# Edge convolution with residual and normalisation over 32 graphs, in pairs

A Trainium2 kernel in raw Bass, and a series of changes to it. Each change is traced through the code, then its result is given.

The kernel takes 32 graphs of 256 nodes as 16 pairs, with many buffers double-buffered by `side`. For each pair the vector engine builds masks, degrees and ranks, the tensor engine transposes, sorts and projects through PSUM banks, the scalar engine copies banks to SBUF, and gpsimd subtracts to split values into high, middle and low parts. Neighbour terms are gathered in units of one or more slots into three `ring` banks, added on the vector engine, projected, unsorted and normalised, while the next pair is prepared. Most orders between engines and within one are counted semaphore waits that grow with the pair, through `pair.n` or `pair.half`. A second path, `general`, sits under `eng.If(needed > 0)` for graphs whose degrees exceed the slots in `CAPS`.

## The inputs

The reference program's inputs, by name, type and shape:

~~~text
x: float32 [32, 256, 64]
adj: float32 [32, 256, 256]
L0_gnn_W1: float32 [128, 192]
L0_gnn_b1: float32 [192]
L0_gnn_W2: float32 [192, 64]
L0_gnn_b2: float32 [64]
~~~

## The kernel

This version passes the check below. Parts that the changes do not touch are left out, as marked.

~~~python
from contextlib import ExitStack
import numpy as np
import concourse.bass as bass
from concourse import mybir
ALU = mybir.AluOpType
ACT = mybir.ActivationFunctionType
F32 = mybir.dt.float32
BF16 = mybir.dt.bfloat16
F16 = mybir.dt.float16
I32 = mybir.dt.int32
AX = mybir.AxisListType
GRAPHS, N, F, H, O = 32, 256, 64, 192, 64
EPS = 1e-5
P = 128
NT = N // P
PAIRS = GRAPHS // 2
HT = H - P
TILES = 2 * NT
MARK = 2 * N
SMALL, NSMALL = 16, 8
CAPS = [256, 256, 256, 224, 184, 128, 88, 48, 48] + [SMALL] * NSMALL
START = [sum(CAPS[:s]) for s in range(len(CAPS))]
COLS = sum(CAPS)
BIG_SLOTS = len(CAPS) - NSMALL
def slots_given(rank):
    return sum(c > rank for c in CAPS)
UNITS = [
    ("main", 0, 1, [(0, 1)]),
    ("tail", 0, 2, [(0, 2)]),
    ("main", 1, 2, [(1, 1)]),
    ("tail", 2, 4, [(2, 1), (3, 1)]),
    ("main", 2, 3, [(2, 1)]),
    ("tail", 4, 7, [(4, 1), (5, 1), (6, 1)]),
# ... lines 34 to 39 left out
NU = len(UNITS)
BANKS = 3
def unit_cols(unit):
    _, s0, s1, _ = UNITS[unit]
    return START[s0], sum(CAPS[s0:s1])
def adds_of(unit):
    return sum(1 if s0 >= BIG_SLOTS else n for s0, n in UNITS[unit][3])
SHIFTS = [len(u[3]) for u in UNITS]
SHIFTS_BEFORE = [sum(SHIFTS[:u]) for u in range(NU + 1)]
ADDS_BEFORE = [sum(adds_of(i) for i in range(u)) for u in range(NU + 1)]
NSHIFT, NADD = SHIFTS_BEFORE[NU], ADDS_BEFORE[NU]
NHOT = BIG_SLOTS + 1
CONSTS = {}
def constants():
    p = np.arange(P)[:, None]
    node = np.arange(TILES * P)[None, :] % N
    parts = dict(
# ... lines 57 to 62 left out
        small_marks=np.broadcast_to(
            np.repeat(MARK + BIG_SLOTS + np.arange(NSMALL), SMALL)[None, :], (P, NSMALL * SMALL)),
        marks=np.broadcast_to(MARK + np.arange(N)[None, :], (P, N)),
        eps=np.full((P, 1), EPS),
# ... lines 67 to 81 left out
    def next(self):
        return Pair(self.i, self.offset + 1, self.general)
    def prev(self):
        return Pair(self.i, self.offset - 1, self.general)
def wait(eng, sem, value):
    if isinstance(value, int) and value <= 0:
        return
    eng.wait_ge(sem, value)
def build(nc, x, xT, adj, w1, b1, w2, b2, consts, out):
# ... lines 91 to 94 left out
    with ExitStack() as ctx:
        def sb(name, shape, dt=F32):
            return ctx.enter_context(nc.sbuf_tensor(name, shape, dt))
        def bank(name):
            return ctx.enter_context(nc.psum_tensor(name, [P, 512], F32))
        def sem(name):
            return ctx.enter_context(nc.semaphore(name))
# ... lines 102 to 156 left out
        NTMP = 3
# ... lines 158 to 167 left out
        o_sb = both("o_sb", [P, TILES, O])
        bx0, bx1, bx2, bx3 = (bank(f"bx{i}") for i in range(4))
        by = bank("by")
        ring = [bank(f"ring{i}") for i in range(BANKS)]
        consts_loaded, weights_loaded = sem("consts_loaded"), sem("weights_loaded")
        consts_ready, weights_ready = sem("consts_ready"), sem("weights_ready")
        adj_loaded = [sem(f"adj_loaded{s}") for s in range(2)]
        x_loaded = [sem(f"x_loaded{s}") for s in range(2)]
# ... lines 176 to 184 left out
        slots_ready = sem("slots_ready")
        slots_copied = sem("slots_copied")
        excess_ready = sem("excess_ready")
        excess_copied = sem("excess_copied")
        over_ready = sem("over_ready")
        over_added = sem("over_added")
        deg_row_ready = sem("deg_row_ready")
        xh_ready, xr_ready = sem("xh_ready"), sem("xr_ready")
        xm_ready, xl_ready = sem("xm_ready"), sem("xl_ready")
        xs_ready, xs_copied = sem("xs_ready"), sem("xs_copied")
        u_ready, u_copied = sem("u_ready"), sem("u_copied")
        v_ready, vh_ready = sem("v_ready"), sem("vh_ready")
        vr_ready, vm_ready, vl_ready = sem("vr_ready"), sem("vm_ready"), sem("vl_ready")
# ... lines 198 to 202 left out
        added = sem("added")
        permT_ready, permT_copied = sem("permT_ready"), sem("permT_copied")
        y_ready, y_copied = sem("y_ready"), sem("y_copied")
        z_ready, z_added = sem("z_ready"), sem("z_added")
        stats_ready, moments_ready = sem("stats_ready"), sem("moments_ready")
        std_ready, rstd_ready = sem("std_ready"), sem("rstd_ready")
        normed = sem("normed")
        over_all = sem("over_all")
        general_hot, general_gathered = sem("general_hot"), sem("general_gathered")
        general_step = sem("general_step")
        general_summed = sem("general_summed")
        block = ctx.enter_context(nc.Block())
        def general_loop(eng, body, after=None):
            wait(eng, over_all, 1)
            needed = eng.value_load(over_int[0:1, 0:1], min_val=0, max_val=GRAPHS * N * N)
            with eng.If(needed > 0):
                with eng.Fori(0, PAIRS // 2) as i:
                    for side in range(2):
                        pair = Pair(i, side, general=True)
                        wait(eng, normed, pair.n)
                        body(pair)
                if after:
                    after()
        @block.sync
        def _(eng):
            eng.dma_start(cst[:, :], consts[:, :]).then_inc(consts_loaded, 16)
            def load_adj(pair):
                if not pair.general:
                    wait(eng, masks_ready, pair.n - 1)
                eng.dma_start(adj_sb[pair.side][:, :, :], adj_v[pair.data]).then_inc(adj_loaded[pair.side], 16)
            def load_xT(pair):
                if not pair.general:
                    wait(eng, v_ready, 2 * (pair.n - 1))
                eng.dma_start(xT_sb[pair.side][:, :], xT_v[pair.data]).then_inc(xT_loaded[pair.side], 16)
            def load_x(pair):
                if not pair.general:
                    wait(eng, z_added, pair.n - 1)
                eng.dma_start(x_sb[pair.side][:, :, :], x_v[pair.data]).then_inc(x_loaded[pair.side], 16)
            def store(pair):
                wait(eng, normed, pair.n + 1)
                eng.dma_start(out_v[pair.data], o_sb[pair.side][:, :, :]).then_inc(stored[pair.side], 16)
            def body(pair, first=False, ahead=2):
                if ahead == 2:
                    load_adj(pair.next().next())
                    load_xT(pair.next().next())
                if ahead >= 1:
                    load_x(pair.next())
                if not first:
                    store(pair.prev())
            load_adj(Pair(0, 0))
            load_x(Pair(0, 0))
            eng.dma_start(w1a[:, :], w1[0:F, :]).then_inc(weights_loaded, 16)
            eng.dma_start(w1b[:, :], w1[F:2 * F, :]).then_inc(weights_loaded, 16)
            for half in range(2):
                rows = slice(half * HT, half * HT + HT)
                eng.dma_start(b1t[rows, :], b1[P:H].rearrange("(h one) -> h one", one=1)).then_inc(weights_loaded, 16)
                eng.dma_start(w2t[rows, half, :], w2[P:H, :]).then_inc(weights_loaded, 16)
            eng.dma_start(b1m[:, :], b1[0:P].rearrange("(h one) -> h one", one=1)).then_inc(weights_loaded, 16)
            eng.dma_start(w2m[:, :], w2[0:P, :]).then_inc(weights_loaded, 16)
            eng.dma_start(b2r[:, :], b2.rearrange("(one o) -> one o", one=1)).then_inc(weights_loaded, 16)
            load_xT(Pair(0, 0))
            load_adj(Pair(0, 1))
            load_xT(Pair(0, 1))
            body(Pair(0, 0), first=True)
            body(Pair(0, 1))
            with eng.Fori(1, (PAIRS - 2) // 2) as i:
                body(Pair(i, 0))
                body(Pair(i, 1))
            body(Pair(0, PAIRS - 2), ahead=1)
            body(Pair(0, PAIRS - 1), ahead=0)
            store(Pair(0, PAIRS - 1))
            for side in range(2):
                wait(eng, stored[side], 16 * (PAIRS // 2))
            def general(pair):
                load_adj(pair)
                load_xT(pair)
                load_x(pair)
                store(pair)
            def all_stored():
                for side in range(2):
                    wait(eng, stored[side], 16 * PAIRS)
            general_loop(eng, general, all_stored)
        @block.gpsimd
        def _(eng):
            def split_x(pair):
                wait(eng, xh_ready, pair.n + 1)
                wait(eng, xm_ready, pair.n)
                eng.tensor_tensor(xr[:, :, :], x_sb[pair.side][:, :, :], xh[:, :, :],
                                  ALU.subtract).then_inc(xr_ready, 1)
                wait(eng, xm_ready, pair.n + 1)
                wait(eng, xr_ready, pair.n + 1)
                eng.tensor_tensor(xl[:, :, :], xr[:, :, :], xm[:, :, :], ALU.subtract).then_inc(xl_ready, 1)
            def row_of_degrees(pair):
                wait(eng, excess_copied, pair.n + 1)
                wait(eng, y_ready, pair.n - 1)
                if pair.general:
                    eng.tensor_tensor(deg_row[pair.side][:, :], excess[:, :],
                                      ones[0:1, 0:1].to_broadcast([1, 2 * N]), ALU.mult).then_inc(deg_row_ready, 1)
                    return
                eng.tensor_tensor(deg_row[pair.side][:, :], excess[:, :], neg_given[0:1, :],
                                  ALU.subtract).then_inc(deg_row_ready, 1)
                wait(eng, over_ready, pair.n + 1)
                wait(eng, over_added, pair.n + 1)
                eng.tensor_tensor(over_sum[:, :], over_sum[:, :], over[:, :], ALU.add).then_inc(over_added, 1)
            def split_v(pair, g):
                wait(eng, vm_ready, 2 * pair.n + g + 1)
                if not pair.general:
                    wait(eng, gathered, NU * (pair.n - 1))
                c = slice(g * NT, g * NT + NT)
                eng.tensor_tensor(vl[pair.side][:, c, :], vr[:, c, :], vm[pair.side][:, c, :],
                                  ALU.subtract).then_inc(vl_ready, 1)
            def prepare(pair):
                split_x(pair)
                row_of_degrees(pair)
                split_v(pair, 0)
                split_v(pair, 1)
            wait(eng, consts_ready, 7)
            prepare(Pair(0, 0))
            prepare(Pair(0, 1))
            with eng.Fori(1, PAIRS // 2) as i:
                prepare(Pair(i, 0))
                prepare(Pair(i, 1))
            wait(eng, over_added, PAIRS + 1)
            eng.tensor_copy(over_int[:, :], over_sum[:, :]).then_inc(over_all, 1)
            general_loop(eng, prepare)
        @block.scalar
        def _(eng):
# ... lines 330 to 333 left out
            wait(eng, weights_loaded, 16 * 9)
            eng.mul(w1n[:, :], w1b[:, :], -1.0).then_inc(weights_ready, 1)
            def high_x(pair):
                wait(eng, x_loaded[pair.side], 16 * (pair.half + 1))
                wait(eng, xs_ready, pair.n)
                eng.copy(xh[:, :, :], x_sb[pair.side][:, :, :]).then_inc(xh_ready, 1)
# ... lines 340 to 342 left out
            def copy_maskT(pair):
                for g, b in enumerate((bx1, bx2)):
                    wait(eng, maskT_ready, 2 * pair.n + g + 1)
                    wait(eng, slots_ready, 2 * (pair.n - 1) + g + 1)
                    eng.copy(maskT[:, g * NT:g * NT + NT, :].rearrange("p t r -> p (t r)"),
                             b[:, :]).then_inc(maskT_copied, 1)
            def copy_slots(pair):
                if not pair.general:
                    wait(eng, hot_ready, NHOT * pair.n)
                for g, b in enumerate((bx0, bx1)):
                    wait(eng, slots_ready, 2 * pair.n + g + 1)
                    eng.copy(slotT[:, g * NT:g * NT + NT, :].rearrange("p t r -> p (t r)"),
                             b[:, :]).then_inc(slots_copied, 1)
            def copy_excess(pair):
                wait(eng, excess_ready, pair.n + 1)
                wait(eng, deg_row_ready, pair.n)
                eng.copy(excess[:, :], bx3[0:1, :]).then_inc(excess_copied, 1)
                if not pair.general:
                    wait(eng, excess_copied, pair.n + 1)
                    wait(eng, over_added, pair.n + 1)
                    eng.activation(excess_junk[:, :], excess[:, :], ACT.Relu,
                                   accum_out=over[:, :]).then_inc(over_ready, 1)
            def copy_xs(pair):
                wait(eng, xs_ready, pair.n + 1)
                wait(eng, u_ready, 2 * pair.n)
                eng.copy(xs[:, :], bx2[0:F, :]).then_inc(xs_copied, 1)
            def copy_u(pair):
                if not pair.general:
                    wait(eng, shifted, NSHIFT * (pair.n - 1))
                wait(eng, u_ready, 2 * pair.n + 1)
                eng.activation(um[pair.side][:, :, :].rearrange("p g r -> p (g r)"), bx0[:, :], ACT.Identity,
                               bias=b1m[:, 0:1]).then_inc(u_copied, 1)
                wait(eng, u_ready, 2 * pair.n + 2)
                eng.activation(ut[pair.side][:, :], bx1[:, 0:N], ACT.Identity,
                               bias=b1t[:, 0:1]).then_inc(u_copied, 1)
            def high_v(pair, g):
                wait(eng, v_ready, 2 * pair.n + g + 1)
                if not pair.general:
                    wait(eng, gathered, NU * (pair.n - 1))
                b = (bx2, bx1)[g]
                eng.copy(vh[pair.side][:, g * NT:g * NT + NT, :].rearrange("p t h -> p (t h)"),
                         b[:, 0:NT * H]).then_inc(vh_ready, 1)
            def middle_v(pair, g):
                wait(eng, vr_ready, 2 * pair.n + g + 1)
                eng.copy(vm[pair.side][:, g * NT:g * NT + NT, :],
                         vr[:, g * NT:g * NT + NT, :]).then_inc(vm_ready, 1)
            def copy_permT(pair):
                wait(eng, permT_ready, pair.n + 1)
                wait(eng, z_ready, pair.n)
                eng.copy(permT[:, :, :].rearrange("p t n -> p (t n)"), bx3[:, :].bitcast(BF16)).then_inc(permT_copied, 1)
            def copy_y(pair):
                wait(eng, y_ready, pair.n + 1)
                wait(eng, z_ready, pair.n)
                eng.copy(y_sb[:, :, :].rearrange("p t o -> p (t o)"), by[:, 0:TILES * O]).then_inc(y_copied, 1)
            def deviation(pair):
                wait(eng, moments_ready, 5 * (pair.n + 1))
                wait(eng, rstd_ready, pair.n)
                eng.activation(std[:, :], spread[:, :], ACT.Sqrt, scale=1.0 / O,
                               bias=const("eps")).then_inc(std_ready, 1)
            def body(pair, prepare=True, finish=True):
                if prepare:
                    new = pair.next()
                if finish:
                    old = pair.prev()
                    copy_permT(old)
                    copy_y(old)
                if prepare:
                    high_x(new)
                    middle_x(new)
                    copy_maskT(new)
                if finish:
                    deviation(old)
                if prepare:
                    copy_excess(new)
                    copy_slots(new)
                    copy_xs(new)
                    copy_u(new)
                    high_v(new, 0)
                    high_v(new, 1)
                    middle_v(new, 0)
                    middle_v(new, 1)
            body(Pair(0, -1), finish=False)
            body(Pair(0, 0), finish=False)
            body(Pair(0, 1))
            with eng.Fori(1, PAIRS // 2 - 1) as i:
                body(Pair(i, 0))
                body(Pair(i, 1))
            body(Pair(0, PAIRS - 2))
            body(Pair(0, PAIRS - 1), prepare=False)
            body(Pair(0, PAIRS), prepare=False)
            def general(pair):
                body(pair.prev(), finish=False)
                body(pair.next(), prepare=False)
            general_loop(eng, general)
        @block.tensor
        def _(eng):
            wait(eng, consts_ready, 7)
            wait(eng, weights_ready, 4)
            def keys(pair):
                wait(eng, degrees_ready, 2 * (pair.n + 1))
                wait(eng, u_copied, 2 * pair.n)
                for c in range(TILES):
                    eng.matmul(bx0[:, c * P:c * P + P], deg16[pair.side][:, c:c + 1].to_broadcast([P, P]),
                               ident[:, :], start=True, stop=False)
                    last = eng.matmul(bx0[:, c * P:c * P + P], ones[0:1, :], tie_row[0:1, c * P:c * P + P],
                                      start=False, stop=True)
                last.then_inc(keys_ready, 1)
            def turn_masks(pair):
                wait(eng, perm_ready, pair.n + 1)
                wait(eng, vr_ready, 2 * pair.n)
                for g, b in enumerate((bx1, bx2)):
                    for k in range(NT):
                        for t in range(NT):
# ... lines 456 to 458 left out
            def excesses(pair):
# ... lines 460 to 463 left out
                for g in range(2):
# ... lines 465 to 469 left out
                    if not pair.general:
                        last = eng.matmul(bx3[:, g * N:g * N + N], ones[0:1, :], neg_given[0:1, g * N:g * N + N],
                                          start=False, stop=True)
                last.then_inc(excess_ready, 1)
            def number_slots(pair):
                for g, b in enumerate((bx0, bx1)):
                    wait(eng, maskT_copied, 2 * pair.n + g + 1)
                    eng.matmul(b[:, 0:N], before[:, :], maskT[:, g * NT, :], start=True, stop=True)
                    eng.matmul(b[:, N:2 * N], ones[:, :], maskT[:, g * NT, :], start=True, stop=False)
                    eng.matmul(b[:, N:2 * N], before[:, :], maskT[:, g * NT + 1, :], start=False,
                               stop=True).then_inc(slots_ready, 1)
            def sort_x(pair):
                wait(eng, xl_ready, pair.n + 1)
                wait(eng, maskT_copied, 2 * pair.n + 2)
                steps = [(t, part) for t in range(NT) for part in (xh, xm, xl)]
                for g in range(2):
                    for s, (t, part) in enumerate(steps):
                        last = eng.matmul(bx2[0:F, g * N:g * N + N], part[:, g * NT + t, :],
                                          perm[pair.side][:, g * NT + t, :], start=(s == 0),
                                          stop=(s == len(steps) - 1))
                last.then_inc(xs_ready, 1)
            def hidden_u(pair):
                wait(eng, xs_copied, pair.n + 1)
                wait(eng, slots_copied, 2 * pair.n + 2)
                eng.matmul(bx0[:, :], w1ab[:, 0:P], xs[:, :], start=True, stop=True).then_inc(u_ready, 1)
                for g in range(2):
                    last = eng.matmul(bx1[g * HT:g * HT + HT, 0:N], w1ab[:, P:H], xs[:, g * N:g * N + N],
                                      start=True, stop=True, skip_group_check=True)
                last.then_inc(u_ready, 1)
            def hidden_v(pair, g):
                wait(eng, xT_loaded[pair.side], 16 * (pair.half + 1))
                if g == 1:
                    wait(eng, u_copied, 2 * pair.n + 2)
                b = (bx2, bx1)[g]
                for t in range(NT):
                    last = eng.matmul(b[:, t * H:t * H + H], xT_sb[pair.side][:, (g * NT + t) * P:(g * NT + t + 1) * P],
                                      w1n[0:F, :], start=True, stop=True)
                last.then_inc(v_ready, 1)
            def turn_perm(pair, next_started=True):
                wait(eng, perm_ready, pair.n + 1)
                wait(eng, sums_started, 3 * (pair.n + (2 if next_started else 1)))
                wait(eng, excess_copied, pair.n + (2 if next_started else 1))
                to = bx3[:, :].bitcast(BF16)
                for g in range(2):
                    for r in range(NT):
                        for t in range(NT):
                            at = (g * NT + r) * N + t * P
                            last = eng.transpose(to[:, at:at + P], perm[pair.side][:, g * NT + t, r * P:r * P + P],
                                                 ident[:, :])
                last.then_inc(permT_ready, 1)
            def project(pair):
                if pair.general:
                    wait(eng, general_summed, pair.data + 1)
                else:
                    wait(eng, added, NADD * (pair.n + 1))
                wait(eng, deg_row_ready, pair.n + 1)
                wait(eng, z_added, pair.n)
                for g in range(2):
                    for r in range(NT):
                        to = by[:, (g * NT + r) * O:(g * NT + r + 1) * O]
                        cols = slice(r * P, r * P + P)
                        eng.matmul(to, sm[pair.side][:, g, cols], w2m[:, :], start=True, stop=False)
                        eng.matmul(to, st[pair.side][:, cols], w2t[:, g, :], start=False, stop=False)
                        last = eng.matmul(to, deg_row[pair.side][0:1, g * N + r * P:g * N + r * P + P], b2r[:, :],
                                          start=False, stop=True)
                last.then_inc(y_ready, 1)
            def unsort_y(pair):
                wait(eng, y_copied, pair.n + 1)
                wait(eng, permT_copied, pair.n + 1)
                for g in range(2):
                    for t in range(NT):
                        at = TILES * O + (g * NT + t) * O
                        for r in range(NT):
                            last = eng.matmul(by[:, at:at + O], permT[:, g * NT + r, t * P:t * P + P],
                                              y_sb[:, g * NT + r, :], start=(r == 0), stop=(r == NT - 1))
                last.then_inc(z_ready, 1)
            def gather_into(side, b, tile, selection, n):
                steps = [(k, part) for k in range(NT) for part in (vh, vm, vl)]
                if tile == "main":
                    for g in range(2):
                        for s, (k, part) in enumerate(steps):
                            last = eng.matmul(b[:, g * n:g * n + n], part[side][:, g * NT + k, 0:P],
                                              selection(g * NT + k), start=(s == 0), stop=(s == len(steps) - 1))
                else:
                    for s, (k, part) in enumerate(steps):
                        for g in range(2):
                            last = eng.matmul(b[g * HT:g * HT + HT, 0:n], part[side][:, g * NT + k, P:H],
                                              selection(g * NT + k), start=(s == 0), stop=(s == len(steps) - 1),
                                              skip_group_check=True)
                return last
            def gather(pair, unit):
                tile, s0, s1, _ = UNITS[unit]
                c0, n = unit_cols(unit)
                if unit == 0:
                    wait(eng, vl_ready, 2 * (pair.n + 1))
                wait(eng, hot_ready, NHOT * pair.n + min(s1, NHOT))
                if unit >= BANKS:
                    wait(eng, shifted, NSHIFT * pair.n + SHIFTS_BEFORE[unit - BANKS + 1])
                else:
                    before_it = max(u for u in range(NU) if u % BANKS == unit)
                    wait(eng, shifted, NSHIFT * (pair.n - 1) + SHIFTS_BEFORE[before_it + 1])
                b = ring[unit % BANKS]
                gather_into(pair.side, b, tile, lambda c: hot[pair.side][:, c, c0:c0 + n], n).then_inc(gathered, 1)
            def prepare_all(pair):
                keys(pair)
                turn_masks(pair)
                excesses(pair)
                number_slots(pair)
                sort_x(pair)
                hidden_u(pair)
                hidden_v(pair, 0)
                hidden_v(pair, 1)
            def body(pair, prepare=True, finish=True):
                new = pair.next()
                old = pair.prev()
                gather(pair, 0)
                gather(pair, 1)
                if finish:
                    turn_perm(old)
                    project(old)
                if prepare:
                    keys(new)
                gather(pair, 2)
                gather(pair, 3)
                if finish:
                    unsort_y(old)
                if prepare:
                    turn_masks(new)
                    excesses(new)
                gather(pair, 4)
                if prepare:
                    number_slots(new)
                    sort_x(new)
                gather(pair, 5)
                if prepare:
                    hidden_u(new)
                    hidden_v(new, 0)
                gather(pair, 6)
                if prepare:
                    hidden_v(new, 1)
                for unit in range(7, NU):
                    gather(pair, unit)
            prepare_all(Pair(0, 0))
            body(Pair(0, 0), finish=False)
            body(Pair(0, 1))
            with eng.Fori(1, PAIRS // 2 - 1) as i:
                body(Pair(i, 0))
                body(Pair(i, 1))
            body(Pair(0, PAIRS - 2))
            body(Pair(0, PAIRS - 1), prepare=False)
            last_pair = Pair(0, PAIRS - 1)
            turn_perm(last_pair, next_started=False)
            project(last_pair)
            unsort_y(last_pair)
            def general(pair):
                prepare_all(pair)
                with eng.Fori(0, N) as s:
                    wait(eng, vl_ready, 2 * (pair.n + 1))
                    wait(eng, general_hot, pair.data * N + s + 1)
                    gather_into(pair.side, ring[0], "main", lambda c: hot[0][:, c, 0:N], N)
                    gather_into(pair.side, ring[1], "tail", lambda c: hot[0][:, c, 0:N], N
                                ).then_inc(general_gathered, 1)
                turn_perm(pair, next_started=False)
                project(pair)
                unsort_y(pair)
            general_loop(eng, general)
        @block.vector
        def _(eng):
            eng.memset(over_sum[:, :], 0.0).then_inc(over_added, 1)
            for half in range(2):
                other = slice((1 - half) * HT, (2 - half) * HT)
                eng.memset(w2t[other, half, :], 0.0).then_inc(weights_ready, 1)
            eng.memset(ones[:, :], 1.0).then_inc(consts_ready, 1)
            wait(eng, weights_loaded, 16 * 9)
            eng.tensor_tensor(w1ab[:, :], w1a[:, :], w1b[:, :], ALU.add).then_inc(weights_ready, 1)
            wait(eng, consts_ready, 7)
            def masks(pair):
                wait(eng, adj_loaded[pair.side], 16 * (pair.half + 1))
                wait(eng, excess_ready, pair.n - 1)
                for c in range(TILES):
                    last = eng.tensor_scalar(mask[pair.side][:, c, :], adj_sb[pair.side][:, c, :], 0.0, None,
                                             ALU.is_gt, ALU.add, accum_out=deg[pair.side][:, c:c + 1])
                last.then_inc(masks_ready, 1)
                wait(eng, masks_ready, pair.n + 1)
# ... lines 654 to 656 left out
            def ranks(pair):
                wait(eng, keys_ready, pair.n + 1)
                for c in range(TILES):
                    g = c // NT
                    last = eng.tensor_scalar(junk[:, c, :], bx0[:, g * N:g * N + N], key[:, c:c + 1], None,
                                             ALU.is_gt, ALU.add, accum_out=rank[:, c:c + 1])
                last.then_inc(ranks_ready, 1)
# ... lines 664 to 669 left out
            def start_sums(pair):
                wait(eng, u_copied, 2 * (pair.n + 1))
                wait(eng, excess_ready, pair.n + 1)
                wait(eng, y_ready, pair.n - 1)
# ... lines 674 to 681 left out
                for g in range(2):
                    rows = slice(g * HT, g * HT + HT)
                    eng.scalar_tensor_tensor(out=st[side][rows, :], in0=ut[side][rows, :], scalar=0.0,
                                             in1=bx3[rows, g * N:g * N + N], op0=ALU.max,
                                             op1=ALU.mult).then_inc(sums_started, 1)
            def rest_v(pair, g):
                wait(eng, vh_ready, 2 * pair.n + g + 1)
                wait(eng, vl_ready, 2 * pair.n)
                c = slice(g * NT, g * NT + NT)
                eng.tensor_tensor(vr[:, c, :].rearrange("p t h -> p (t h)"), (bx2, bx1)[g][:, 0:NT * H],
                                  vh[pair.side][:, c, :].rearrange("p t h -> p (t h)"),
                                  ALU.subtract).then_inc(vr_ready, 1)
            def selections(pair, first, last):
                if first == 0:
                    wait(eng, slots_copied, 2 * (pair.n + 1))
                    wait(eng, gathered, NU * (pair.n - 1))
                side = pair.side
# ... lines 699 to 733 left out
            def add(pair, unit):
                tile = UNITS[unit][0]
                side = pair.side
                sums = sm[side] if tile == "main" else st[side]
                t = tmp[unit % NTMP]
                wait(eng, shifted, NSHIFT * pair.n + SHIFTS_BEFORE[unit + 1])
                if unit == 0:
                    wait(eng, sums_started, 3 * (pair.n + 1))
                done = ADDS_BEFORE[unit]
                for first, slots in UNITS[unit][3]:
                    cap = CAPS[first]
                    v = views(pair, unit, (first, slots), t)
                    if first < BIG_SLOTS:
                        for s in range(slots):
                            to = sums[:, :, 0:cap] if tile == "main" else sums[:, 0:cap]
                            wait(eng, added, NADD * pair.n + done)
                            eng.scalar_tensor_tensor(out=to, in0=v[:, :, s, :] if tile == "main" else v[:, s, :],
                                                     scalar=0.0, in1=to, op0=ALU.max,
                                                     op1=ALU.add).then_inc(added, 1)
                            done += 1
                        continue
                    k = 1 if tile == "main" else 0
                    eng.tensor_scalar(v, v, 0.0, None, ALU.max).then_inc(clamped, 1)
                    wait(eng, clamped, 2 * pair.n + k + 1)
                    if tile == "main":
                        part, to = small_sum[:, :, :], sums[:, :, 0:SMALL]
                        turned = v.rearrange("p g s r -> p g r s")
                    else:
                        part, to = small_sum[:, 0, :], sums[:, 0:SMALL]
                        turned = v.rearrange("p s r -> p r s")
                    eng.tensor_reduce(part, turned, AX.X, ALU.add).then_inc(reduced, 1)
                    wait(eng, reduced, 2 * pair.n + k + 1)
                    wait(eng, added, NADD * pair.n + done)
                    eng.tensor_tensor(to, to, part, ALU.add).then_inc(added, 1)
                    done += 1
            def normalise(pair):
                side = pair.side
                wait(eng, z_ready, pair.n + 1)
                zf = z[:, :, :].rearrange("p t o -> p (t o)")
                eng.tensor_tensor(zf, by[:, TILES * O:2 * TILES * O],
                                  x_sb[side][:, :, :].rearrange("p t f -> p (t f)"), ALU.add).then_inc(z_added, 1)
                wait(eng, z_added, pair.n + 1)
                for c in range(TILES):
                    eng.bn_stats(stats[:, c, :], z[:, c, :]).then_inc(stats_ready, 1)
                wait(eng, stats_ready, TILES * (pair.n + 1))
                eng.tensor_tensor(apart[:, :], stats[:, :, 1], stats[:, :, 4], ALU.subtract).then_inc(moments_ready, 1)
                eng.tensor_tensor(within[:, :], stats[:, :, 2], stats[:, :, 5], ALU.add).then_inc(moments_ready, 1)
                wait(eng, moments_ready, 5 * pair.n + 1)
                eng.scalar_tensor_tensor(out=mean[:, :], in0=apart[:, :], scalar=-0.5, in1=stats[:, :, 1],
                                         op0=ALU.mult, op1=ALU.add).then_inc(moments_ready, 1)
                eng.scalar_tensor_tensor(out=across[:, :], in0=apart[:, :], scalar=O / 4.0, in1=apart[:, :],
                                         op0=ALU.mult, op1=ALU.mult).then_inc(moments_ready, 1)
                wait(eng, moments_ready, 5 * pair.n + 4)
                eng.tensor_tensor(spread[:, :], within[:, :], across[:, :], ALU.add).then_inc(moments_ready, 1)
            def scale(pair):
                side = pair.side
                wait(eng, std_ready, pair.n + 1)
                eng.reciprocal(rstd[:, :], std[:, :]).then_inc(rstd_ready, 1)
                wait(eng, rstd_ready, pair.n + 1)
                wait(eng, stored[side], 16 * pair.half)
                for c in range(TILES):
                    last = eng.tensor_scalar(o_sb[side][:, c, :], z[:, c, :], mean[:, c:c + 1], rstd[:, c:c + 1],
                                             ALU.subtract, ALU.mult)
                last.then_inc(normed, 1)
            def prepare_all(pair):
                masks(pair)
                ranks(pair)
                start_sums(pair)
                rest_v(pair, 0)
                rest_v(pair, 1)
                if not pair.general:
                    selections(pair, 0, NHOT)
            def body(pair, prepare=True, finish=True):
                new = pair.next()
                old = pair.prev()
                shift(pair, 0)
                if prepare:
                    masks(new)
                shift(pair, 1)
                add(pair, 0)
                shift(pair, 2)
                if prepare:
                    ranks(new)
                add(pair, 1)
                shift(pair, 3)
                add(pair, 2)
                shift(pair, 4)
                add(pair, 3)
                if finish:
                    normalise(old)
                shift(pair, 5)
                add(pair, 4)
                if finish:
                    scale(old)
                shift(pair, 6)
                add(pair, 5)
                if prepare:
                    start_sums(new)
                    rest_v(new, 0)
                shift(pair, 7)
                add(pair, 6)
                if prepare:
                    rest_v(new, 1)
                    selections(new, 0, 1)
                shift(pair, 8)
                add(pair, 7)
                if prepare:
                    selections(new, 1, 3)
                shift(pair, 9)
                add(pair, 8)
                if prepare:
                    selections(new, 3, 5)
                shift(pair, 10)
                add(pair, 9)
                if prepare:
                    selections(new, 5, NHOT)
                add(pair, 10)
            prepare_all(Pair(0, 0))
            body(Pair(0, 0), finish=False)
            body(Pair(0, 1))
            with eng.Fori(1, PAIRS // 2 - 1) as i:
                body(Pair(i, 0))
                body(Pair(i, 1))
            body(Pair(0, PAIRS - 2))
            body(Pair(0, PAIRS - 1), prepare=False)
            normalise(Pair(0, PAIRS - 1))
            scale(Pair(0, PAIRS - 1))
            GENERAL_STEPS = 8
            def general(pair):
                side = pair.side
                prepare_all(pair)
                with eng.Fori(0, N) as s:
                    wait(eng, slots_copied, 2 * (pair.n + 1))
                    wait(eng, sums_started, 3 * (pair.n + 1))
                    number = pair.data * N + s
                    step = 0
                    def then(instruction):
                        nonlocal step
                        step += 1
                        instruction.then_inc(general_step, 1)
                        wait(eng, general_step, number * GENERAL_STEPS + step)
                    mark = const("marks")[:, bass.ds(s, 1)]
                    slot = const("iota")[:, bass.ds(s, 1)]
                    eng.tensor_scalar(hot[0][:, :, 0:N], slotT[:, :, :], mark, None,
                                      ALU.is_equal).then_inc(general_hot, 1)
                    wait(eng, general_gathered, number + 1)
                    then(eng.tensor_tensor(tmp[0][:, :], ring[0][:, :],
                                           um[side][:, :, :].rearrange("p g r -> p (g r)"), ALU.add))
                    then(eng.scalar_tensor_tensor(out=tmp[0][:, :], in0=bx3[:, :], scalar=slot, in1=tmp[0][:, :],
                                                  op0=ALU.is_gt, op1=ALU.mult))
                    sf = sm[side][:, :, :].rearrange("p g r -> p (g r)")
                    then(eng.scalar_tensor_tensor(out=sf, in0=tmp[0][:, :], scalar=0.0, in1=sf,
                                                  op0=ALU.max, op1=ALU.add))
                    then(eng.tensor_tensor(tmp[1][:, 0:N], ring[1][:, 0:N], ut[side][:, :], ALU.add))
                    for g in range(2):
                        rows = slice(g * HT, g * HT + HT)
                        then(eng.scalar_tensor_tensor(out=tmp[1][rows, 0:N], in0=bx3[rows, g * N:g * N + N],
                                                      scalar=slot[rows, :], in1=tmp[1][rows, 0:N],
                                                      op0=ALU.is_gt, op1=ALU.mult))
                    then(eng.scalar_tensor_tensor(out=st[side][:, :], in0=tmp[1][:, 0:N], scalar=0.0,
                                                  in1=st[side][:, :], op0=ALU.max, op1=ALU.add))
                    then(eng.tensor_copy(junk[:, 0, 0:1], rank[:, 0:1]))
                eng.tensor_copy(junk[:, 0, 0:1], rank[:, 0:1]).then_inc(general_summed, 1)
                normalise(pair)
                scale(pair)
            general_loop(eng, general)
def kernel(**inputs):
    import concourse.bacc as bacc
    from concourse.bass_utils import run_bass_kernel_spmd
    nc = bacc.Bacc("TRN2", target_bir_lowering=False, num_devices=1)
# ... lines 904 to 914 left out
    args = [nc.dram_tensor(name, a.shape, mybir.dt.from_np(a.dtype), kind="ExternalInput").ap()
            for name, a in arrays.items()]
    out = nc.dram_tensor("out", (GRAPHS, N, F), F32, kind="ExternalOutput").ap()
# ... lines 918 to 920 left out
~~~

## The check

Each version is built for the chip and then run in the instruction-level simulator with its race detector on. The run must end, and the outputs must be finite and agree with the reference within bounds. A version can fail by a data race (a PSUM bank conflict among them), a semaphore race, a deadlock, NaN or inf, wrong values, a read of memory that it has not written, or a refusal by the build. The simulator fills memory that was never written with NaN and refuses most reads of bytes that still belong to an earlier tile.

## Change 1, to the kernel above

~~~diff
--- before.py
+++ after.py
@@ -212,6 +212,12 @@
         general_step = sem("general_step")
         general_summed = sem("general_summed")
         block = ctx.enter_context(nc.Block())
+        def pair_loop(eng, body):
+            body(Pair(0, 0))
+            with eng.Fori(0, (PAIRS - 2) // 2) as i:
+                body(Pair(i, 1))
+                body(Pair(i, 2))
+            body(Pair(0, PAIRS - 1))
         def general_loop(eng, body, after=None):
             wait(eng, over_all, 1)
             needed = eng.value_load(over_int[0:1, 0:1], min_val=0, max_val=GRAPHS * N * N)
@@ -284,6 +290,10 @@
             general_loop(eng, general, all_stored)
         @block.gpsimd
         def _(eng):
+            eng.memset(over_sum[:, :], 0.0).then_inc(over_added, 1)
+            for half in range(2):
+                other = slice((1 - half) * HT, (2 - half) * HT)
+                eng.memset(w2t[other, half, :], 0.0).then_inc(weights_ready, 1)
             def split_x(pair):
                 wait(eng, xh_ready, pair.n + 1)
                 wait(eng, xm_ready, pair.n)
@@ -423,11 +433,9 @@
                     middle_v(new, 1)
             body(Pair(0, -1), finish=False)
             body(Pair(0, 0), finish=False)
-            body(Pair(0, 1))
-            with eng.Fori(1, PAIRS // 2 - 1) as i:
-                body(Pair(i, 0))
+            with eng.Fori(0, (PAIRS - 2) // 2) as i:
                 body(Pair(i, 1))
-            body(Pair(0, PAIRS - 2))
+                body(Pair(i, 2))
             body(Pair(0, PAIRS - 1), prepare=False)
             body(Pair(0, PAIRS), prepare=False)
             def general(pair):
@@ -490,8 +498,9 @@
                 last.then_inc(xs_ready, 1)
             def hidden_u(pair):
                 wait(eng, xs_copied, pair.n + 1)
+                wait(eng, slots_copied, 2 * pair.n + 1)
+                eng.matmul(bx0[:, :], w1ab[:, 0:P], xs[:, :], start=True, stop=True).then_inc(u_ready, 1)
                 wait(eng, slots_copied, 2 * pair.n + 2)
-                eng.matmul(bx0[:, :], w1ab[:, 0:P], xs[:, :], start=True, stop=True).then_inc(u_ready, 1)
                 for g in range(2):
                     last = eng.matmul(bx1[g * HT:g * HT + HT, 0:N], w1ab[:, P:H], xs[:, g * N:g * N + N],
                                       start=True, stop=True, skip_group_check=True)
@@ -611,11 +620,9 @@
                     gather(pair, unit)
             prepare_all(Pair(0, 0))
             body(Pair(0, 0), finish=False)
-            body(Pair(0, 1))
-            with eng.Fori(1, PAIRS // 2 - 1) as i:
-                body(Pair(i, 0))
+            with eng.Fori(0, (PAIRS - 2) // 2) as i:
                 body(Pair(i, 1))
-            body(Pair(0, PAIRS - 2))
+                body(Pair(i, 2))
             body(Pair(0, PAIRS - 1), prepare=False)
             last_pair = Pair(0, PAIRS - 1)
             turn_perm(last_pair, next_started=False)
@@ -635,10 +642,6 @@
             general_loop(eng, general)
         @block.vector
         def _(eng):
-            eng.memset(over_sum[:, :], 0.0).then_inc(over_added, 1)
-            for half in range(2):
-                other = slice((1 - half) * HT, (2 - half) * HT)
-                eng.memset(w2t[other, half, :], 0.0).then_inc(weights_ready, 1)
             eng.memset(ones[:, :], 1.0).then_inc(consts_ready, 1)
             wait(eng, weights_loaded, 16 * 9)
             eng.tensor_tensor(w1ab[:, :], w1a[:, :], w1b[:, :], ALU.add).then_inc(weights_ready, 1)
@@ -850,11 +853,9 @@
                 add(pair, 10)
             prepare_all(Pair(0, 0))
             body(Pair(0, 0), finish=False)
-            body(Pair(0, 1))
-            with eng.Fori(1, PAIRS // 2 - 1) as i:
-                body(Pair(i, 0))
+            with eng.Fori(0, (PAIRS - 2) // 2) as i:
                 body(Pair(i, 1))
-            body(Pair(0, PAIRS - 2))
+                body(Pair(i, 2))
             body(Pair(0, PAIRS - 1), prepare=False)
             normalise(Pair(0, PAIRS - 1))
             scale(Pair(0, PAIRS - 1))
~~~

The `over_sum` and `w2t` memsets move from vector to gpsimd, the pair loops are regrouped, an uncalled `pair_loop` is added, and `hidden_u` splits its `slots_copied` wait. Two things are to be checked: whether `slots_copied` at `2 * pair.n + 1` covers every earlier read of `bx0`, and whether `over_added` and `weights_ready` still order the memsets before all uses of `over_sum` and `w2t`.

`number_slots` fills `bx0` for g = 0 and `bx1` for g = 1, and `copy_slots` reads them in that order, adding 1 to `slots_copied` after each. Older readers of `bx0` had to be done before `number_slots` overwrote it. Count `2 * pair.n + 1` therefore frees `bx0`, and `bx1` keeps its wait at `+ 2`.

`weights_ready` still receives two memsets, `w1n` and `w1ab`, four against the wait for 4. The first addition to `over_sum` waits for `over_added` 1, which only the memset supplies. Both places hold.

The gpsimd queue breaks against itself. For `half` 0 it clears `w2t` on partitions 64 to 127, and for pair 0 it then awaits only `consts_ready` and `xh_ready` before writing `xr` on all 128. The memset raises `weights_ready`, which gpsimd never awaits. The Trainium skill's GPSIMD page says consecutive Pool instructions are no barrier between cores. Core k serves partitions 16k to 16k + 15 of every instruction. Counted from the instruction's first partition, partitions 64 to 79 fall to core 0 in the memset, which starts at 64, and to core 4 in the write of `xr`, which starts at 0, so two cores can write one partition group at once.

Verdict: it fails with a data race.

Result: the version failed with a data race.

~~~text
RaceCondition: Serialization hazard (Pool instruction with Q7 core 0 writing SBUF partitions 64-79 then Pool instruction with Q7 core 4 writing SBUF partitions 64-79): the earlier instruction is Pool instruction #6 and engine Pool is only synchronized with Pool instructions through #4 when the current instruction issues; two Q7 cores both reading, or both writing, the same 16 SBUF partitions at the same time can corrupt data and hang the Pool engine (seen on trn2 hardware). Make the Pool engine wait for the earlier instruction's completion before it issues the current one.
Earlier instruction:
I-230 :  PL Memset out=[dt.float32@w2t_set+8192:[[128, 64], [1, 64]]] mode=Const constant=0  update:S[weights_ready]++1
Current instruction:
[cut]
~~~

## Change 2, to the kernel above

~~~diff
--- before.py
+++ after.py
@@ -212,6 +212,12 @@
         general_step = sem("general_step")
         general_summed = sem("general_summed")
         block = ctx.enter_context(nc.Block())
+        def pair_loop(eng, body):
+            body(Pair(0, 0))
+            with eng.Fori(0, (PAIRS - 2) // 2) as i:
+                body(Pair(i, 1))
+                body(Pair(i, 2))
+            body(Pair(0, PAIRS - 1))
         def general_loop(eng, body, after=None):
             wait(eng, over_all, 1)
             needed = eng.value_load(over_int[0:1, 0:1], min_val=0, max_val=GRAPHS * N * N)
@@ -379,7 +385,7 @@
                 wait(eng, v_ready, 2 * pair.n + g + 1)
                 if not pair.general:
                     wait(eng, gathered, NU * (pair.n - 1))
-                b = (bx2, bx1)[g]
+                b = (bx1, bx2)[g]
                 eng.copy(vh[pair.side][:, g * NT:g * NT + NT, :].rearrange("p t h -> p (t h)"),
                          b[:, 0:NT * H]).then_inc(vh_ready, 1)
             def middle_v(pair, g):
@@ -423,11 +429,9 @@
                     middle_v(new, 1)
             body(Pair(0, -1), finish=False)
             body(Pair(0, 0), finish=False)
-            body(Pair(0, 1))
-            with eng.Fori(1, PAIRS // 2 - 1) as i:
-                body(Pair(i, 0))
+            with eng.Fori(0, (PAIRS - 2) // 2) as i:
                 body(Pair(i, 1))
-            body(Pair(0, PAIRS - 2))
+                body(Pair(i, 2))
             body(Pair(0, PAIRS - 1), prepare=False)
             body(Pair(0, PAIRS), prepare=False)
             def general(pair):
@@ -437,7 +441,7 @@
         @block.tensor
         def _(eng):
             wait(eng, consts_ready, 7)
-            wait(eng, weights_ready, 4)
+            wait(eng, weights_ready, 2)
             def keys(pair):
                 wait(eng, degrees_ready, 2 * (pair.n + 1))
                 wait(eng, u_copied, 2 * pair.n)
@@ -482,11 +486,11 @@
                 wait(eng, xl_ready, pair.n + 1)
                 wait(eng, maskT_copied, 2 * pair.n + 2)
                 steps = [(t, part) for t in range(NT) for part in (xh, xm, xl)]
-                for g in range(2):
-                    for s, (t, part) in enumerate(steps):
-                        last = eng.matmul(bx2[0:F, g * N:g * N + N], part[:, g * NT + t, :],
+                for s, (t, part) in enumerate(steps):
+                    for g in range(2):
+                        last = eng.matmul(bx2[g * F:g * F + F, 0:N], part[:, g * NT + t, :],
                                           perm[pair.side][:, g * NT + t, :], start=(s == 0),
-                                          stop=(s == len(steps) - 1))
+                                          stop=(s == len(steps) - 1), skip_group_check=True)
                 last.then_inc(xs_ready, 1)
             def hidden_u(pair):
                 wait(eng, xs_copied, pair.n + 1)
@@ -611,11 +615,9 @@
                     gather(pair, unit)
             prepare_all(Pair(0, 0))
             body(Pair(0, 0), finish=False)
-            body(Pair(0, 1))
-            with eng.Fori(1, PAIRS // 2 - 1) as i:
-                body(Pair(i, 0))
+            with eng.Fori(0, (PAIRS - 2) // 2) as i:
                 body(Pair(i, 1))
-            body(Pair(0, PAIRS - 2))
+                body(Pair(i, 2))
             body(Pair(0, PAIRS - 1), prepare=False)
             last_pair = Pair(0, PAIRS - 1)
             turn_perm(last_pair, next_started=False)
@@ -850,11 +852,9 @@
                 add(pair, 10)
             prepare_all(Pair(0, 0))
             body(Pair(0, 0), finish=False)
-            body(Pair(0, 1))
-            with eng.Fori(1, PAIRS // 2 - 1) as i:
-                body(Pair(i, 0))
+            with eng.Fori(0, (PAIRS - 2) // 2) as i:
                 body(Pair(i, 1))
-            body(Pair(0, PAIRS - 2))
+                body(Pair(i, 2))
             body(Pair(0, PAIRS - 1), prepare=False)
             normalise(Pair(0, PAIRS - 1))
             scale(Pair(0, PAIRS - 1))
~~~

The change swaps the banks in `high_v`, has `sort_x` stack the two graphs on partitions of `bx2`, lowers the tensor engine's `weights_ready` wait to 2, regroups pair loops and adds an uncalled `pair_loop`. Two things are to be checked: whether `copy_xs` reads exactly the part of `bx2` that `sort_x` writes, and whether `high_v` reads the bank that `hidden_v` fills for each `g`.

`sort_x` now writes graph 0 to partitions 0 to 63 and graph 1 to partitions 64 to 127 of `bx2`, both in columns 0 to 255. `copy_xs` still reads `bx2[0:F, :]`, which is partitions 0 to 63 and all 512 columns. Columns 256 to 511 there hold leftovers of the turned mask, and graph 1's sorted rows are never read. That gives wrong values, which only the comparison after the run would show.

`hidden_v` keeps `b = (bx2, bx1)[g]`, while `high_v` has `b = (bx1, bx2)[g]`. For pair 0, `hidden_v` with g = 0 fills `bx2` and raises `v_ready` to 1. With g = 1 it waits for `u_copied` 2 as well as `xT_loaded`, then writes `bx1` with two matmuls of 192 columns.

The scalar engine, having raised `u_copied` to 2 in `copy_u`, goes on to `high_v(new, 0)`. Its wait for `v_ready` 1 is already satisfiable, and it reads `bx1[:, 0:384]`. Only `v_ready` 2 would mark the end of those matmuls. The read and the writes share one bank on all 128 partitions unordered, during the first pair.

Verdict: it fails with a data race.

Result: the version failed with a data race.

~~~text
PsumBankConflict: PSUM bank conflict (core 0): Activation READ(bx1) and the earlier PE WRITE(bx1) both use PSUM bank 1, partitions 0-31, and nothing orders them: the earlier instruction is PE instruction #47 and engine Activation is only synchronized with PE instructions through #45. Two engines may not access one 2048-byte PSUM bank within the same 32-partition quadrant at the same time, reads included and whether or not their bytes overlap (here partitions 0-127 on PE and 0-127 on Activation): the bank is one single-ported RAM per partition and the hardware does not arbitrate. On trn2 the NEFF runs to completion and NRT reports TRAINIUM_NC_ERROR_TYPE_PSUM_COLLISION (NRT_EXEC_COMPLETED_WITH_ERR, code 1004), a colliding read can return corrupted data and a colliding Activation or DVE write is mostly dropped; measured for every pairing of a PE write, an Activation read or write and a DVE read or write in one block, clean across quadrants and across banks. Order the two with a semaphore wait, or put them on different banks. (neuron-cc's scheduler fences such pairs, in a pass concourse does not run; Tile serializes the accesses to each PSUM bank.)
[cut]
~~~

## Change 3, to the kernel above

~~~diff
--- before.py
+++ after.py
@@ -498,9 +498,8 @@
                 last.then_inc(u_ready, 1)
             def hidden_v(pair, g):
                 wait(eng, xT_loaded[pair.side], 16 * (pair.half + 1))
-                if g == 1:
-                    wait(eng, u_copied, 2 * pair.n + 2)
-                b = (bx2, bx1)[g]
+                wait(eng, (slots_copied, u_copied)[g], 2 * pair.n + 2)
+                b = (bx1, bx2)[g]
                 for t in range(NT):
                     last = eng.matmul(b[:, t * H:t * H + H], xT_sb[pair.side][:, (g * NT + t) * P:(g * NT + t + 1) * P],
                                       w1n[0:F, :], start=True, stop=True)
@@ -525,6 +524,7 @@
                 wait(eng, deg_row_ready, pair.n + 1)
                 wait(eng, z_added, pair.n)
                 for g in range(2):
+                    rows = slice(g * HT, g * HT + HT)
                     for r in range(NT):
                         to = by[:, (g * NT + r) * O:(g * NT + r + 1) * O]
                         cols = slice(r * P, r * P + P)
~~~

In `hidden_v` the two banks trade places and each `g` gets its own wait, on `slots_copied` or `u_copied`; `project` gains an unused `rows`. Two things are to be checked: whether the `slots_copied` wait keeps the `g == 0` matmuls from overwriting `bx1` before `copy_u` has read it, and whether `high_v` and `rest_v` read the bank that `hidden_v` fills for each `g`.

`hidden_u` writes `bx1[g * HT:g * HT + HT, 0:N]` for both graphs and raises `u_ready` to 2 on pair 0. `copy_u` reads `bx1[:, 0:N]` after that count and then raises `u_copied` to 2. Next on the tensor queue is `hidden_v` with g = 0, which now targets `bx1`. Besides `xT_loaded`, its wait is `slots_copied` at `2 * pair.n + 2`, a count that `hidden_u` had already awaited before its own matmuls, so it holds nothing back.

The two matmuls of 192 columns can therefore write `bx1` as soon as `hidden_u` is through and `xT_sb` is loaded, while the scalar engine is released by `u_ready` 2 to read the same bank. No semaphore runs from that read to those writes. Both cover partitions 0 to 127, so the bank is shared in every quadrant, and the u values can also be overwritten.

`high_v` and `rest_v` still take `(bx2, bx1)[g]` against `(bx1, bx2)[g]` in `hidden_v`, so each reads the other graph's bank. That second fault is met later, because the scalar queue issues `copy_u(new)` before `high_v(new, 0)`.

Verdict: it fails with a data race.

Result: the version failed with a data race.

~~~text
PsumBankConflict: PSUM bank conflict (core 0): Activation READ(bx1) and the earlier PE WRITE(bx1) both use PSUM bank 1, partitions 0-31, and nothing orders them: the earlier instruction is PE instruction #45 and engine Activation is only synchronized with PE instructions through #43. Two engines may not access one 2048-byte PSUM bank within the same 32-partition quadrant at the same time, reads included and whether or not their bytes overlap (here partitions 0-127 on PE and 0-127 on Activation): the bank is one single-ported RAM per partition and the hardware does not arbitrate. On trn2 the NEFF runs to completion and NRT reports TRAINIUM_NC_ERROR_TYPE_PSUM_COLLISION (NRT_EXEC_COMPLETED_WITH_ERR, code 1004), a colliding read can return corrupted data and a colliding Activation or DVE write is mostly dropped; measured for every pairing of a PE write, an Activation read or write and a DVE read or write in one block, clean across quadrants and across banks. Order the two with a semaphore wait, or put them on different banks. (neuron-cc's scheduler fences such pairs, in a pass concourse does not run; Tile serializes the accesses to each PSUM bank.)
[cut]
~~~
